# A change to a kernel

A Trainium2 kernel in raw Bass. Each change is traced through the code before it is run; then its result is given, and at the end why.

## The inputs

From the reference program:

~~~python
kernel_name = 'mk_decoder_postln_d4_seqx_r8_9a095b'
~~~

The reference program's inputs, by name, type and shape:

~~~text
x: float32 [16, 128, 128]
ctx_1024: float32 [16, 128, 128]
mask_BxSxS2_ik1: int32 [16, 128, 128]
mask_BxS2_if1: int32 [16, 128]
L0_attn_W_ih: float32 [80, 128]
L0_attn_W_hh: float32 [80, 20]
L0_attn_b_ih: float32 [80]
L0_attn_b_hh: float32 [80]
L0_attn_W_mu: float32 [3, 20]
L0_attn_b_mu: float32 [3]
L0_attn_W_sig: float32 [1, 20]
L0_attn_b_sig: float32 [1]
L0_xattn_Wq: float32 [128, 128]
L0_xattn_bq: float32 [128]
L0_xattn_Wk: float32 [128, 128]
L0_xattn_bk: float32 [128]
L0_xattn_Wv: float32 [128, 128]
L0_xattn_bv: float32 [128]
L0_xattn_Wo: float32 [128, 128]
L0_xattn_bo: float32 [128]
L0_ffn_g_info: float32 [12, 2, 128]
L0_ffn_W_qkv: float32 [128, 384]
L0_ffn_W_proj: float32 [128, 128]
L0_ffn_b_proj: float32 [128]
L1_attn_Wqkv: float32 [384, 128]
L1_attn_bqkv: float32 [384]
L1_attn_Wout: float32 [128, 128]
L1_attn_bout: float32 [128]
L1_attn_gamma: float32 [128]
L1_attn_beta: float32 [128]
L1_xattn_Wq: float32 [128, 128]
L1_xattn_bq: float32 [128]
L1_xattn_Wk: float32 [128, 128]
L1_xattn_bk: float32 [128]
L1_xattn_Wv: float32 [128, 128]
L1_xattn_bv: float32 [128]
L1_ffn_ln1_g: float32 [128]
L1_ffn_ln1_b: float32 [128]
L1_ffn_w1: float32 [512, 128]
L1_ffn_b1: float32 [512]
L1_ffn_ln2_g: float32 [512]
L1_ffn_ln2_b: float32 [512]
L1_ffn_w2: float32 [128, 512]
L1_ffn_b2: float32 [128]
L2_attn_q_w1: float32 [128, 512]
L2_attn_q_b1: float32 [512]
L2_attn_q_w2: float32 [512, 128]
L2_attn_q_b2: float32 [128]
L2_attn_k_w1: float32 [128, 512]
L2_attn_k_b1: float32 [512]
L2_attn_k_w2: float32 [512, 128]
L2_attn_k_b2: float32 [128]
L2_attn_v_w1: float32 [128, 512]
L2_attn_v_b1: float32 [512]
L2_attn_v_w2: float32 [512, 128]
L2_attn_v_b2: float32 [128]
L2_attn_proj_w: float32 [128, 128]
L2_attn_proj_b: float32 [128]
L2_xattn_Wq: float32 [128, 128]
L2_xattn_bq: float32 [128]
L2_xattn_Wk: float32 [128, 128]
L2_xattn_bk: float32 [128]
L2_xattn_Wv: float32 [128, 128]
L2_xattn_bv: float32 [128]
L2_xattn_Wo: float32 [128, 128]
L2_xattn_bo: float32 [128]
L2_ffn_ln1_g: float32 [128]
L2_ffn_ln1_b: float32 [128]
L2_ffn_w1: float32 [512, 128]
L2_ffn_b1: float32 [512]
L2_ffn_ln2_g: float32 [512]
L2_ffn_ln2_b: float32 [512]
L2_ffn_w2: float32 [128, 512]
L2_ffn_b2: float32 [128]
L3_attn_Wq: float32 [128, 128]
L3_attn_bq: float32 [128]
L3_attn_Wk: float32 [128, 8]
L3_attn_bk: float32 [8]
L3_attn_Wv: float32 [128, 8]
L3_attn_bv: float32 [8]
L3_attn_Wo: float32 [128, 128]
L3_attn_bo: float32 [128]
L3_xattn_ln_m_g: float32 [128]
L3_xattn_ln_m_b: float32 [128]
L3_xattn_ln_l_g: float32 [128]
L3_xattn_ln_l_b: float32 [128]
L3_xattn_Wq: float32 [128, 1024]
L3_xattn_Wkv: float32 [128, 2048]
L3_xattn_Wout: float32 [1024, 128]
L3_ffn_Wg: float32 [8, 128]
L3_ffn_W1: float32 [8, 512, 128]
L3_ffn_b1: float32 [8, 512]
L3_ffn_Wo: float32 [128, 256]
L3_ffn_bo: float32 [128]
~~~

## The kernel

This version passes the check below. Parts that the changes do not touch are left out, as marked.

~~~python
import math
from contextlib import ExitStack
import numpy as np
import concourse.bass as bass
from concourse import mybir
F32 = mybir.dt.float32
BF16 = mybir.dt.bfloat16
I32 = mybir.dt.int32
ACT = mybir.ActivationFunctionType
ALU = mybir.AluOpType
AXX = mybir.AxisListType.X
BATCH, TOK, DIM, HEADS = 16, 128, 128, 16
# ... lines 13 to 17 left out
FF = 512
# ... lines 19 to 23 left out
SCALE = 1.0 / math.sqrt(HD)
# ... lines 25 to 43 left out
W_REST = Columns(("x2", 512), ("mqa", 512), ("mqa_turned", 256), ("ff2_up", FF), ("ff2_down", FF))
# ... lines 45 to 50 left out
ROWS = Columns(("g_query", 128), ("lin_g", 128), ("lin_b", 128), ("ff1_bo", 128), ("ff2_g1", 128), ("ff2_b1", 128), ("ff2_g2", FF),
               ("ff2_b2", FF), ("ff2_up", FF), ("ff2_down", 128), ("moe_bo", 128), ("mu_b", 4))
COLS = Columns(("mlp_up", 12), ("mlp_down", 2), ("lat_mg", 1), ("lat_mb", 1), ("lat_lg", 1), ("lat_lb", 1),
               ("ff1_g1", 1), ("ff1_b1", 1), ("ff1_g2", 4), ("ff1_b2", 4))
CONST = Columns(("ident", 128), ("rel", 128), ("tri", 128), ("triT", 128), ("causal", 128),
                ("cos", 128), ("sin", 128), ("headmask", HEADS), ("tilemask", 4), ("foldmask", 4), ("blockmask", 128),
                ("regsel", 128), ("notreg", 1), ("regscale", 1), ("minushalf", 16),
                ("step", 128), ("earlier", 64), ("seqmask", BATCH), ("second", 1))
VAUG = slice(0, 512)
ARENA = 11200
ATT = Columns(("kept", 512), ("x", 128), ("c", 128), ("xcT", 128), ("qT", 128), ("kT", 128),
              ("wide", 512), ("P", 2048), ("PT", 2048), ("O", 128), ("OnT", 128), ("r", 128),
              ("m", 16), ("rec", 16), ("stats", 8), ("mv", 4), ("rstd", 1), ("m2", 4),
              ("regq", REG_ROWS))
QKV_KEPT = ATT.size
KEPT_END = QKV_KEPT + PAIRS * 384
assert KEPT_END + 1792 <= ARENA
MLP_SEQS = 4
MLP_GROUPS = BATCH // MLP_SEQS
MLP_TOK = MLP_SEQS * TOK
MLP = Columns(("kept", 512), ("xT", 2 * MLP_TOK), ("G", 6 * FF))
assert MLP.size <= QKV_KEPT
LAT = Columns(("n", 256), ("nT", 256), ("qT", 1024), ("kT", 2048),
              ("V", 2 * XH * XD), ("P", 2048), ("PT", 2048), ("O", 1024), ("r", 128),
              ("m", 16), ("rec", 16), ("stats", 16), ("mv", 4), ("rstd", 4))
MOE = Columns(("sig", 768), ("t", 1024), ("acc", 512), ("accT", 512), ("base", 256), ("r", 256), ("stats", 12), ("mv", 4),
              ("rstd", 2))
MOE_AT = LAT.at["kT"][0]
assert MOE_AT + MOE.size <= LAT.at["PT"][0]
FF1 = Columns(("xn", 128), ("xnT", 128), ("u", FF), ("uT", FF), ("xb", 128), ("r", 128), ("stats", 18), ("mv", 6),
# ... lines 81 to 87 stand in the diff
LIN_AT = QKV_KEPT + 1344
assert LIN_AT + LIN.size <= ARENA
for c in (ATT, MLP, LAT):
    assert c.size <= ARENA
def decoder(nc, x_tok, x_T, ctx_tok, ctx_T, mask, mask_row, w_early, w_late, w_last, w_rest, bias, cols, rows,
            const, out, last=S_MOE):
    ctx = ExitStack()
    with ctx:
        def sb(name, shape, dt=F32):
            return ctx.enter_context(nc.sbuf_tensor(name, shape, dt))
        def sem(name):
            return ctx.enter_context(nc.semaphore(name))
        x_all = sb("x_all", [128, BATCH, DIM])
        xT_all = sb("xT_all", [128, BATCH, TOK])
        ctx_all = xT_all
        ctxT_all = sb("ctxT_all", [128, BATCH, TOK])
        maskadd = sb("maskadd", [128, BATCH, TOK], BF16)
        WA = sb("WA", [128, max(W_EARLY.size, W_LATE.size)])
        WB = sb("WB", [128, W_REST.size])
        bias3 = sb("bias3", [128, 128 * BIAS_COLS], BF16)
        minus_round = sb("minus_round", [128, 1])
        plus_round = sb("plus_round", [128, 1])
        half_b = sb("half_b", [128, 128], BF16)
        R = sb("R", [128, ROWS.size])
        C = sb("C", [128, CONST.size])
        arena = [sb(f"arena{s}", [128, ARENA]) for s in range(2)]
        ident_b = sb("ident_b", [128, 128], BF16)
        causal_b = sb("causal_b", [128, 128], BF16)
        ones_b = sb("ones_b", [128, 128], BF16)
# ... lines 117 to 119 left out
        small = sb("small", [128, 112])
# ... lines 121 to 131 left out
        ps = [[ctx.enter_context(nc.psum_tensor(f"ps{s}_{k}", [128, 512], F32)) for k in range(4)]
              for s in range(2)]
        ident = C[:, CONST("ident")]
# ... lines 135 to 218 left out
        lin_s = sem("lin_s")
        lin_sm = sem("lin_sm")
        lin_relu = sem("lin_relu")
        lin_tri = sem("lin_tri")
        lin_oT = sem("lin_oT")
        lin_oT_sb = sem("lin_oT_sb")
        lin_o = sem("lin_o")
        lin_div = sem("lin_div")
        lin_on = sem("lin_on")
        lin_on_sb = sem("lin_on_sb")
        lin_yread = sem("lin_yread")
        h_sb = sem("h_sb")
        mid_var = sem("mid_var")
        mid_rstd = sem("mid_rstd")
        f_ready = sem("f_ready")
        f_fold = sem("f_fold")
        f_sums = sem("f_sums")
        f_var = sem("f_var")
        f_rstd = sem("f_rstd")
        f_xb = sem("f_xb")
        f_xn = sem("f_xn")
        f_xnT = sem("f_xnT")
        f_xnT_sb = sem("f_xnT_sb")
        f_up = sem("f_up")
        f_act = sem("f_act")
        f_uT = sem("f_uT")
        f_uT_sb = sem("f_uT_sb")
        f_y = sem("f_y")
# ... lines 247 to 253 stand in the diff
        mlp_ps = sem("mlp_ps")
        mlp_act = sem("mlp_act")
        mlp_out = sem("mlp_out")
        kept_sb = sem("kept_sb")
        w_qk = sem("w_qk")
        w_qk_sb = sem("w_qk_sb")
        w_s = sem("w_s")
        w_m = sem("w_m")
        w_e = sem("w_e")
        w_T = sem("w_T")
        w_Tsb = sem("w_Tsb")
        l_q = sem("l_q")
        l_qsb = sem("l_qsb")
        l_k = sem("l_k")
        l_ksb = sem("l_ksb")
        l_v = sem("l_v")
        l_vsb = sem("l_vsb")
        l_s = sem("l_s")
        l_sub = sem("l_sub")
        l_exp = sem("l_exp")
        l_rec = sem("l_rec")
        l_T = sem("l_T")
        l_Tsb = sem("l_Tsb")
        l_o = sem("l_o")
        l_osb = sem("l_osb")
        l_osum = sem("l_osum")
        ytail_read = sem("ytail_read")
        gate_ps = sem("gate_ps")
# ... lines 282 to 306 left out
        def rstd(pool, wait_sem, done_sem, run, i, s, cols, n=1, d=0):
            pool.wait_ge(wait_sem, nth(run, i, s + d))
            nc.gpsimd.tensor_tensor(v_(s, cols, "rstd", 0, n), v_(s, cols, "mv", 1, 2 * n - 1)[:, ::2] if n > 1
                                    else v_(s, cols, "mv", 1, 1),
                                    cst("minushalf")[:, 0:n], ALU.pow).then_inc(done_sem, 1)
        def stats(dve, s, cols, src, width=128, at=0):
            nc.vector.bn_stats(v_(s, cols, "stats", 0, 6), src)
            dve.drain()
            nc.vector.bn_aggr(v_(s, cols, "mv", at, 2), v_(s, cols, "stats", 0, 6))
# ... lines 316 to 318 left out
        def norm(dve, s, cols, dst, src, at=0):
            return nc.vector.tensor_scalar(dst, src, v_(s, cols, "mv", 2 * at, 1),
                                           v_(s, cols, "rstd", at, 1), ALU.subtract, ALU.mult)
        def norm_affine(dve, s, cols, dst, src, gamma, beta, at=0):
            nc.vector.scalar_tensor_tensor(dst, src, v_(s, cols, "mv", 2 * at, 1), R[:, ROWS(gamma)],
                                           ALU.subtract, ALU.mult)
            dve.drain()
            return nc.vector.scalar_tensor_tensor(dst, dst, v_(s, cols, "rstd", at, 1), R[:, ROWS(beta)],
# ... lines 327 to 342 left out
        def tail_stats(dve, run, i, s, cols, y, x=None):
# ... lines 344 to 346 left out
            stats(dve, s, cols, v_(s, cols, "r")).then_inc(var_ok, 1)
# ... lines 348 to 350 left out
        def transpose_x(pe, sub, i, s, cols, src="x", bank=0):
            pe.wait_ge(staged, nth(staged_run[sub], i, s))
            nc.tensor.transpose(ps[s][bank][:, 0:128], v_(s, cols, src), ident).then_inc(xT_ps, 1)
# ... lines 354 to 378 left out
        def has(n):
            return 0 <= n < BATCH
# ... lines 381 to 404 left out
        def satt_pool(pool, sub, kind):
# ... lines 406 to 421 left out
            def finish(n):
                pool.wait_ge(var_ok, of_run(tail_run[sub], n))
                nc.gpsimd.tensor_tensor(v_(n % 2, ATT, "rstd"), v_(n % 2, ATT, "mv", 1, 1), cst("minushalf")[:, 0:1],
                                        ALU.pow).then_inc(rstd_ok, 1)
            def side(n):
                nc.gpsimd.tensor_scalar(side_of(n), side_T[:, 1, :], cst("seqmask")[:, n:n + 1], None,
                                        ALU.mult).then_inc(side_ok, 1)
            if sub == S_REG:
                pool.wait_ge(sim_mid, 5)
                side(0)
                side(1)
            for k in att_steps():
                if sub == S_MQA and has(k + 1):
                    wides(k + 1)
                if has(k - 2):
                    finish(k - 2)
                    if sub == S_X0 and k - 2 >= BATCH - 2:
                        sim_product(pool, k - BATCH)
                if sub != S_MQA and has(k + 2):
                    wides(k + 2)
                if sub == S_REG and has(k + 4):
                    side(k + 4)
                if sub == S_REG and k in (0, 1):
                    reg_queries(pool, k + 2)
        def satt_pe(pe, sub, kind, W, name, bias_name, mask_kind, out_w=384, out_name=None):
            out_name = out_name or name
            a, st = att_run[sub], st_run[sub]
            def rows(t):
                return slice(32 * t, 32 * t + 32)
            def keys_of(n):
                return kept_of(sub, n, 1) if kind == "kept" else v_(n % 2, ATT, "kT")
            def entered(n):
                if sub == S_X0:
                    pe.wait_ge(var_ok, of_run(tail_run[S_LSTM], BATCH - 2 + n))
# ... lines 456 to 462 stand in the diff
                pe.wait_ge(seq_done, ready(sub, n))
                if n < 2:
                    entered(n)
                nc.tensor.transpose(x_part(sub, n), x_all[:, n, :], ident).then_inc(xT_ps, 1)
            def front_qk(n):
                if kind == "kept":
                    return
                pe.wait_ge(xT_sb, of_run(xt_run[sub], n))
                xT = v_(n % 2, ATT, "xcT")
                parts = [(name, 0, xT), (name, 128, ctxT_all[:, n, :] if kind == "cross" else xT)]
                if sub == S_MQA:
                    parts += [("mqa_turned", 0, xT), ("mqa_turned", 128, xT)]
                for m, (w, of, src) in enumerate(parts):
                    o = ps[n % 2][1][:, 128 * m:128 * m + 128]
                    nc.tensor.matmul(o, W[:, name_cols(w, of, 128)], src, start=True, stop=False,
                                     skip_group_check=True)
                    mm = nc.tensor.matmul(o, bias3[:, BIAS(w, of, 128)], ones_b[:, :], start=False, stop=True,
                                          skip_group_check=True)
                mm.then_inc(qkv_ps, 1)
            def front_v(n):
                if kind == "kept":
                    return
                o = v_part(sub, n)
                nc.tensor.matmul(o, ctxT_all[:, n, :] if kind == "cross" else v_(n % 2, ATT, "xcT"),
                                 W[:, name_cols(name, 256, 128)], start=True, stop=False, skip_group_check=True)
                add_bias(o, bias_name, 256, 128).then_inc(qkv_ps, 1)
            def scores(n):
                z = n % 2
# ... lines 491 to 505 left out
                elif n == 1:
                    if sub == S_MQA:
                        pe.wait_ge(f_var, LIN_STEPS + F1_STEPS + f2_count(BATCH + F2_R - 1))
# ... lines 509 to 576 left out
            def heads_T(n):
                s = n % 2
                pe.wait_ge(oT_sb, of_run(a, n))
                for t in range(GROUPS):
                    mm = nc.tensor.transpose(ps[s][3][:, t * 128:(t + 1) * 128],
                                             v_(s, ATT, "P", OT + 128 * t, 128), ident)
                mm.then_inc(o_ps, 1)
            def turned(n):
                pe.wait_ge(o_sb, of_run(a, n))
                to = ps[(n + 1) % 2][0][:, 256:384]
                if sub != S_REG:
                    nc.tensor.transpose(to, v_(n % 2, ATT, "O"), ident).then_inc(on_ps, 1)
                    return
                pe.wait_ge(reg_om, n + 1)
                nc.tensor.matmul(to, v_(n % 2, ATT, "O"), ident, start=True, stop=False, skip_group_check=True)
# ... lines 592 to 616 left out
            def reg_turn(n):
                pe.wait_ge(reg_e, n + 1)
                nc.tensor.transpose(ps[n % 2][1][:, 128:128 + REG_ROWS], reg_(n, "x")[0:REG_ROWS, :],
                                    ident[0:REG_ROWS, 0:REG_ROWS]).then_inc(reg_T, 1)
# ... lines 621 to 672 left out
        def satt_act(act, sub, kind):
            a, st = att_run[sub], st_run[sub]
            for k in att_steps():
# ... lines 676 to 682 left out
                if has(k):
                    for m, t in enumerate(T_ORDER):
                        act.wait_ge(sT_ps, of_run(st, k, GROUPS, m + 1))
                        nc.scalar.activation(v_(s, ATT, "PT", 512 * t, 512), ps[s][t][:, :], ACT.Exp,
                                             scale=SCALE).then_inc(pT_sb, 1)
# ... lines 688 to 716 left out
                if sub == S_REG and has(n):
                    act.wait_ge(reg_m, n + 1)
                    nc.scalar.activation(reg_(n, "x")[0:REG_ROWS, :], ps[n % 2][1][0:REG_ROWS, 0:128], ACT.Exp,
                                         bias=reg_(n, "m2", 1)[0:REG_ROWS, :], scale=SCALE,
# ... lines 721 to 728 left out
        def satt_dve(dve, sub, kind):
# ... lines 730 to 752 left out
            def divided(n):
# ... lines 754 to 757 left out
                nc.vector.reciprocal(rec, o[:, :, HD:HD + 1].rearrange("p h d -> p (h d)"))
# ... lines 759 to 765 left out
            def added(n):
# ... lines 767 to 772 left out
                stats(dve, n % 2, ATT, r).then_inc(var_ok, 1)
# ... lines 774 to 776 left out
            def reg_masked(n):
                m2 = v_(n % 2, ATT, "m2")
                nc.vector.reciprocal(m2[0:REG_ROWS, 3:4], m2[0:REG_ROWS, 1:2])
# ... lines 780 to 827 left out
        def loads(sp):
# ... lines 829 to 837 left out
            sp.dma_start(R[:, :], rows).then_inc(loaded, 16)
# ... lines 839 to 855 left out
        TERN = (("ff1_up", 0), ("ff1_down", 1), ("ff2_up", 2), ("ff2_down", 3))
# ... lines 857 to 859 left out
        def abs_act(act, n):
# ... lines 861 to 863 left out
            nc.scalar.activation(abs_out[:, 256 * half:256 * half + 256], W_of(name, 256 * half, 256), ACT.Abs,
                                 accum_out=small[:, SUMS[half] + k:SUMS[half] + k + 1])
            act.drain()
            act.sem_inc(w_sum, 1)
        def mean_pe(pe):
            pe.wait_ge(w_sum, 2 * len(TERN))
            for half, at in enumerate(SUMS):
                mm = nc.tensor.matmul(ps[1][1][:, 0:4], ones_f[:, :], small[:, at:at + 4], start=half == 0, stop=half == 1)
# ... lines 872 to 901 left out
        def const_dve(dve):
            dve.wait_ge(const_in, 32)
            nc.vector.tensor_copy(ident_b[:, :], ident)
# ... lines 905 to 907 left out
        def mean_dve(dve, n):
            mean, inv, back = small[:, 4:8], small[:, 8:12], small[:, 12:16]
            if n == 0:
                g = R[:, ROWS("g_query")]
# ... lines 912 to 914 left out
            if n == 1:
                nc.vector.tensor_reduce(small[:, 16:32], gsq[:, :].rearrange("p (h d) -> p h d", d=HD), AXX, ALU.add)
# ... lines 917 to 919 left out
            elif n == 3:
                nc.vector.reciprocal(inv, mean)
            else:
                nc.vector.reciprocal(back, inv).then_inc(w_mean, 1)
# ... lines 924 to 936 left out
        def start_pool(pool):
# ... lines 938 to 958 left out
            nc.gpsimd.tensor_tensor(small[:, 32:48], small[:, 16:32], cst("minushalf"), ALU.pow)
            pool.drain()
            gap()
            g3 = R[:, ROWS("g_query")].rearrange("p (h d) -> p h d", d=HD)
            nc.gpsimd.tensor_tensor(g3, g3, small[:, 32:48].unsqueeze(2).broadcast_to([128, HEADS, HD]), ALU.mult)
            for name, k in TERN:
# ... lines 965 to 971 left out
                quarters(lambda t, r, w: nc.gpsimd.tensor_scalar(t, w, small[:, 8 + k:9 + k], ROUND, ALU.mult, ALU.add))
                quarters(lambda t, r, w: nc.gpsimd.tensor_scalar(t, t, ROUND + 1.0, ROUND - 1.0, ALU.min, ALU.max))
                if k < 2:
                    quarters(lambda t, r, w: nc.gpsimd.tensor_scalar(r, t, -ROUND, small[:, 12 + k:13 + k], ALU.add,
# ... lines 976 to 1006 left out
        def fold_dve(dve, n):
# ... lines 1008 to 1021 left out
            if n == 10:
                dve.wait_ge(f_sums, 4)
                bo = R[:, ROWS("ff1_bo")]
# ... lines 1025 to 1035 left out
        def lstm_pe(pe):
# ... lines 1037 to 1084 left out
            nc.tensor.transpose(ps[0][1][:, 0:16], scan_t[:, 4, :], ident[0:16, 0:16])
            nc.tensor.transpose(ps[0][1][:, 16:32], scan_t[:, 5, :], ident[0:16, 0:16]).then_inc(scan_ps, 1)
        def lstm_act(act):
            for g in range(TOK):
# ... lines 1089 to 1096 left out
                nc.scalar.activation(tanh_c[:, :], cell, ACT.Tanh, scale=0.5).then_inc(cell_tanh, 1)
# ... lines 1098 to 1100 left out
            nc.scalar.activation(scan_t[:, 3, :], scan_t[:, 3, :], ACT.Exp, scale=-1.0).then_inc(scan_exp, 1)
        def lstm_dve(dve):
# ... lines 1103 to 1123 left out
            nc.vector.tensor_tensor(z, ms_bank[0:BATCH, :].rearrange("p (t n) -> p t n", n=4),
                                    R[0:BATCH, ROWS("mu_b")].unsqueeze(1).broadcast_to([BATCH, TOK, 4]), ALU.add)
# ... lines 1126 to 1147 left out
        def pos_pool(pool):
# ... lines 1149 to 1158 left out
            def body(i, ahead):
                for s in range(2):
                    rstd(pool, mid_var, mid_rstd, mid_run[S_LSTM], i, s, ATT)
                for s in range(2):
                    rstd(pool, var_ok, rstd_ok, tail_run[S_LSTM], i, s, ATT)
# ... lines 1164 to 1166 left out
        def pos_act(act):
            def front(i, d):
                for s in range(2):
# ... lines 1170 to 1175 left out
                    nc.scalar.activation(v_(s, ATT, "P", 0, 128), v_(s, ATT, "P", 0, 128), ACT.Exp,
                                         scale=mu_cols[:, 1, bass.ds(b, 1)]).then_inc(pos_w, 1)
# ... lines 1178 to 1188 left out
        def pos_pe(pe):
            with pe.Fori(0, PAIRS) as i:
                for s in range(2):
                    pe.wait_ge(pos_masked, nth(0, i, s))
                    nc.tensor.transpose(ps[s][0][:, 0:128], v_(s, ATT, "P", 128, 128), ident).then_inc(pos_T, 1)
# ... lines 1194 to 1198 left out
        def pos_dve(dve):
# ... lines 1200 to 1204 left out
            def body(i, ahead):
                for s in range(2):
                    dve.wait_ge(pos_sq, nth(0, i, s))
                    nc.vector.tensor_scalar(v_(s, ATT, "mv", 1, 1), v_(s, ATT, "m2", 0, 1), 1e-24, None,
                                            ALU.max).then_inc(mid_var, 1)
                for s in range(2):
                    dve.wait_ge(mid_rstd, nth(mid_run[S_LSTM], i, s))
                    dve.wait_ge(y_ps, nth(tail_run[S_LSTM], i, s))
                    nc.vector.scalar_tensor_tensor(v_(s, ATT, "r"), ps[s][1][:, 0:128], v_(s, ATT, "rstd"),
                                                   x_of(i, s), ALU.mult, ALU.add)
                    dve.drain()
                    stats(dve, s, ATT, v_(s, ATT, "r")).then_inc(var_ok, 1)
# ... lines 1217 to 1230 left out
        def sim_turn(pe, g, bank):
            pe.wait_ge(seq_done, ready(S_REG, 4 * g + 3))
            for q in range(4):
                mm = nc.tensor.transpose(bank[:, 128 * q:128 * q + 128], x_all[:, 4 * g + q, :], ident)
# ... lines 1235 to 1255 left out
        def sim_pe(pe):
# ... lines 1257 to 1266 left out
            nc.tensor.transpose(sim_bank[0:16, 0:128], small[:, 48:64], ident).then_inc(sim_rows, 1)
            pe.wait_ge(sim_mid, 2)
            nc.tensor.transpose(sim_bank[0:2, 128:144], small[0:16, 64:66], ident[0:16, 0:16]).then_inc(sim_rows, 1)
            pe.wait_ge(sim_mid, 3)
            nc.tensor.matmul(sim_bank[:, 144:146], ones_f[0:2, :], small[0:2, 68:70], start=True, stop=True,
                             skip_group_check=True).then_inc(sim_rows, 1)
            pe.wait_ge(sim_mid, 4)
            for side in range(2):
                mm = nc.tensor.transpose(sim_bank[:, 256 + 128 * side:384 + 128 * side],
                                         sides[:, side, :, :].rearrange("p t c -> p (t c)"), ident)
# ... lines 1277 to 1309 left out
        def sim_product(pool, g):
# ... lines 1311 to 1313 left out
            nc.gpsimd.tensor_tensor(heads(sim_(g, "dot")), heads(sim_(g, "q")),
                                    R[:, ROWS("g_query")].unsqueeze(1).broadcast_to([128, 4, 128]),
# ... lines 1316 to 1333 left out
        def sim_dve(dve):
# ... lines 1335 to 1339 left out
            def cosines(h):
# ... lines 1341 to 1343 left out
                nc.vector.reciprocal(y, y)
# ... lines 1345 to 1361 left out
            sim = small[:, 48:64]
# ... lines 1363 to 1366 left out
            nc.vector.tensor_reduce(small[0:16, 64:65], sim_bank[0:16, REG:TOK], AXX, ALU.max)
            nc.vector.tensor_reduce(small[0:16, 65:66], sim_bank[0:16, REG:TOK], AXX, ALU.min)
            dve.drain()
            nc.vector.tensor_scalar(small[0:16, 65:66], small[0:16, 65:66], -1.0, None, ALU.mult).then_inc(sim_mid, 1)
            dve.wait_ge(sim_rows, 2)
            nc.vector.tensor_reduce(small[0:2, 67:68], sim_bank[0:2, 128:144], AXX, ALU.max)
            dve.drain()
            nc.vector.tensor_scalar(small[0:2, 68:70], ident[0:2, 0:2], small[0:2, 67:68], None, ALU.mult).then_inc(sim_mid, 1)
            dve.wait_ge(sim_rows, 3)
            nc.vector.tensor_copy(small[:, 70:72], sim_bank[:, 144:146])
            dve.drain()
            nc.vector.tensor_tensor(small[:, 72:73], small[:, 70:71], small[:, 71:72], ALU.add)
            dve.drain()
            nc.vector.reciprocal(small[:, 73:74], small[:, 72:73])
            dve.drain()
            nc.vector.tensor_scalar(sim, sim, small[:, 71:72], small[:, 73:74], ALU.add, ALU.mult)
            dve.drain()
            pos = small[:, 80:96]
# ... lines 1385 to 1393 left out
            nc.vector.tensor_scalar(small[:, 96:112], pos4[:, 0, :], 1.0, None, ALU.add)
            dve.drain()
            nc.vector.tensor_copy(pos4[:, 0, :], small[:, 96:112])
# ... lines 1397 to 1406 left out
        def wide_pool(pool):
# ... lines 1408 to 1417 left out
            def body(i, ahead):
                if ahead:
                    stage(i, 2)
                for s in range(2):
                    rstd(pool, var_ok, rstd_ok, tail_run[S_X1], i, s, ATT)
            pairs(pool, stage, body)
        def wide_pe(pe):
            ones3 = ones_b[:, :]
            def front_x(i, d):
                for s in range(2):
                    pe.wait_ge(staged, nth(staged_run[S_X1], i, s + d))
                    nc.tensor.transpose(ps[s][2][:, 0:128], v_(s, ATT, "x"), ident).then_inc(xT_ps, 1)
# ... lines 1430 to 1441 left out
            def body(i, ahead):
# ... lines 1443 to 1449 left out
                for s in range(2):
                    pe.wait_ge(w_e, nth(0, i, s))
                    nc.tensor.transpose(ps[s][3][:, 0:128], v_(s, ATT, "P", 0, 128), ident).then_inc(w_T, 1)
# ... lines 1453 to 1464 left out
        def wide_act(act):
# ... lines 1466 to 1473 left out
            def body(i, ahead):
                for s in range(2):
                    act.wait_ge(w_m, nth(0, i, s))
                    nc.scalar.activation(v_(s, ATT, "P", 0, 128), ps[s][2][:, 0:128], ACT.Exp, scale=WSCALE,
# ... lines 1478 to 1488 left out
        def wide_dve(dve):
            with dve.Fori(0, PAIRS) as i:
# ... lines 1491 to 1496 left out
                for s in range(2):
                    dve.wait_ge(w_e, nth(0, i, s))
                    nc.vector.reciprocal(v_(s, ATT, "m2", 3, 1), v_(s, ATT, "m2", 1, 1))
# ... lines 1500 to 1504 left out
                    stats(dve, s, ATT, v_(s, ATT, "r")).then_inc(var_ok, 1)
# ... lines 1506 to 1508 left out
        F1_STEPS = F1_X + BATCH + F1_R
# ... lines 1510 to 1516 left out
        def ff1_pool(pool):
            def with_bias(n):
                pool.wait_ge(seq_done, ready(S_FF1, n))
                nc.gpsimd.tensor_tensor(f1_(n, "xb"), x_all[:, n, :], R[:, ROWS("ff1_bo")], ALU.add).then_inc(f_xb, 1)
            pool.wait_ge(f_fold, 8)
            for k in f1_steps():
# ... lines 1523 to 1525 left out
                pool.wait_ge(f_var, LIN_STEPS + f1_count(k))
                nc.gpsimd.tensor_tensor(f1_(k, "rstd", 0, taken), f1_(k, "mv", 1, 2 * taken - 1)[:, ::2],
# ... lines 1528 to 1530 left out
        def ff1_pe(pe):
            def turned_u(n):
                pe.wait_ge(f_act, n + 1)
                for t in range(4):
                    mm = nc.tensor.transpose(ps[n % 2][1][:, 128 * t:128 * t + 128], f1_(n, "u", 128 * t, 128), ident)
                mm.then_inc(f_uT, 1)
            def up(n):
# ... lines 1538 to 1541 left out
                add_bias(o, "ff1_up").then_inc(f_up, 1)
            def turned_x(n):
                pe.wait_ge(f_xn, n + 1)
                nc.tensor.transpose(ps[n % 2][2][:, 0:128], f1_(n, "xn"), ident).then_inc(f_xnT, 1)
            def down(n):
                pe.wait_ge(f_uT_sb, n + 1)
                if n + 2 >= BATCH:
                    pe.wait_ge(f_var, LIN_STEPS + f1_count(n - 1))
# ... lines 1550 to 1564 left out
        def ff1_act(act):
            for k in f1_steps():
# ... lines 1567 to 1570 left out
                if 0 <= n < BATCH:
                    act.wait_ge(f_up, n + 1)
                    nc.scalar.activation(f1_(n, "u"), ps[n % 2][0][:, :], ACT.Gelu).then_inc(f_act, 1)
                n = k + F1_XN
                if 0 <= n < BATCH:
                    act.wait_ge(f_xnT, n + 1)
                    nc.scalar.activation(f1_(n, "xnT"), ps[n % 2][2][:, 0:128], ACT.Identity,
                                         bias=bcols[:, COLS("ff1_b1")], scale=bcols[:, COLS("ff1_g1")]).then_inc(f_xnT_sb, 1)
        def ff1_dve(dve):
            for k in f1_steps():
                now, was = k, k - 1
                taken = 1 if k < 0 else 2 if k == 0 else 3
                if 0 <= k < BATCH:
                    dve.wait_ge(f_act, k + 1)
                    nc.vector.bn_stats(f1_(now, "stats", 6, 6), f1_(k, "u"))
                n = k + F1_X
                if 0 <= n < BATCH:
                    dve.wait_ge(seq_done, ready(S_FF1, n))
                    nc.vector.bn_stats(f1_(now, "stats", 0, 6), x_all[:, n, :])
                if k > -F1_X:
                    dve.wait_ge(f_rstd, LIN_STEPS + f1_count(was))
                n = k + F1_XN
                if 0 <= n < BATCH:
                    nc.vector.tensor_scalar(f1_(n, "xn"), x_all[:, n, :], f1_(was, "mv", 0, 1), f1_(was, "rstd", 0, 1),
                                            ALU.subtract, ALU.mult).then_inc(f_xn, 1)
                n = k - F1_R
                if 0 <= n < BATCH:
                    dve.wait_ge(f_y, BATCH + n + 1)
                    dve.wait_ge(f_xb, BATCH + n + 1)
                    nc.vector.scalar_tensor_tensor(f1_(n, "r"), ps[n % 2][3][:, 0:128], f1_(was, "rstd", 1, 1),
                                                   f1_(n, "xb"), ALU.mult, ALU.add)
                n = k - F1_OUT
                if 0 <= n < BATCH:
                    nc.vector.tensor_scalar(x_all[:, n, :], f1_(n, "r"), f1_(was, "mv", 4, 1), f1_(was, "rstd", 2, 1),
                                            ALU.subtract, ALU.mult).then_inc(seq_done, 1)
                n = k - F1_R
                if 0 <= n < BATCH:
                    dve.drain()
                    nc.vector.bn_stats(f1_(now, "stats", 12, 6), f1_(n, "r"))
                if k > BATCH:
                    continue
                dve.drain()
                for m in range(taken):
                    nc.vector.bn_aggr(f1_(now, "mv", 2 * m, 2), f1_(now, "stats", 6 * m, 6))
                dve.drain()
                v = f1_(now, "mv", 1, 2 * taken - 1)[:, ::2]
                nc.vector.tensor_scalar(v, v, LN_EPS, None, ALU.add).then_inc(f_var, 1)
        F2_X, F2_H, F2_IN, F2_N, F2_R, F2_OUT = 3, 2, 1, 1, 2, 3
        f2_beta = ps[1][3]
        def f2_(n, name, of=0, width=None):
            c = FF2(name, of, width)
            return arena[n % 2][:, QKV_KEPT + c.start:QKV_KEPT + c.stop]
        def f2_steps():
            return range(-F2_X, BATCH + F2_OUT)
        def f2_count(k):
            return k + F2_X + 1
        def f2_scales(k):
            return k + F2_H + 1
        def ff2_pool(pool):
            for k in f2_steps():
                if k < BATCH + F2_R:
                    taken = 1 if k < 0 else 2 if k < F2_R else 3
                    pool.wait_ge(f_var, LIN_STEPS + F1_STEPS + f2_count(k))
                    nc.gpsimd.tensor_tensor(f2_(k, "rstd", 0, taken), f2_(k, "mv", 1, 2 * taken - 1)[:, ::2],
                                            cst("minushalf")[:, 0:taken], ALU.pow).then_inc(f_rstd, 1)
                if has(k):
                    pool.wait_ge(g_mid, k + 1)
                    nc.gpsimd.tensor_tensor(f2_(k, "n"), f2_(k, "n"), R[:, ROWS("ff2_g2")], ALU.mult).then_inc(g_gain, 1)
                    pool.wait_ge(seq_done, ready(S_FF2, k))
                    nc.gpsimd.tensor_tensor(f2_(k, "xb"), x_all[:, k, :], R[:, ROWS("ff2_down")], ALU.add).then_inc(f_xb, 1)
# ... lines 1641 to 1647 stand in the diff
                for t in range(4):
                    mm = nc.tensor.transpose(ps[1][n % 2][:, 128 * t:128 * t + 128], f2_(n, "n", 128 * t, 128), ident)
                mm.then_inc(f_uT, 1)
            def down(n):
                pe.wait_ge(f_uT_sb, BATCH + n + 1)
                y, nbT = ps[1][2][:, 128 * (n % 2):128 * (n % 2) + 128], f2_(n, "nbT").bitcast(BF16)
                for t in range(4):
                    mm = nc.tensor.matmul(y, nbT[:, 128 * t:128 * t + 128], tern_down[:, t, :], start=t == 0, stop=t == 3,
                                          skip_group_check=True)
                mm.then_inc(f_y, 1)
            def turned_h(n):
# ... lines 1659 to 1669 stand in the diff
            for k in f2_steps():
                n = k - 1
                if has(n):
                    act.wait_ge(f_var, LIN_STEPS + F1_STEPS + f2_count(n))
                    nc.scalar.activation(f2_(n, "n"), f2_(n, "u"), ACT.Identity, scale=-1.0,
                                         bias=f2_(n, "mv", 2, 1)).then_inc(g_mid, 1)
                n = k - F2_R
                if has(n):
                    act.wait_ge(f_uT, BATCH + n + 1)
                    nc.scalar.activation(f2_(n, "nbT").bitcast(BF16), ps[1][n % 2][:, :], ACT.Identity, scale=-1.0,
# ... lines 1680 to 1687 stand in the diff
                    nc.scalar.activation(f2_(n, "h"), f2_(n, "h"), ACT.Identity, bias=plus_round[:, 0:1],
                                         scale=f2_(k, "scale", 0, 1)).then_inc(f_xn, 1)
                n = k - F2_N
                if has(n):
                    act.wait_ge(g_scale, f2_scales(k))
                    nc.scalar.activation(f2_(n, "n"), f2_(n, "n"), ACT.Identity, bias=plus_round[:, 0:1],
                                         scale=f2_(k, "scale", 1, 1)).then_inc(g_n, 1)
                n = k + F2_H
                if has(n):
# ... lines 1697 to 1711 stand in the diff
                if k > -F2_X:
                    dve.wait_ge(f_rstd, LIN_STEPS + F1_STEPS + f2_count(was))
# ... lines 1714 to 1725 stand in the diff
                                                   ALU.mult, ALU.add)
                if has(n):
                    dve.wait_ge(g_gain, n + 1)
                    nc.vector.scalar_tensor_tensor(f2_(n, "n"), f2_(n, "n"), f2_(was, "rstd", 1, 1), f2_beta[:, :],
                                                   ALU.mult, ALU.subtract)
                if has(r):
                    dve.wait_ge(f_y, 2 * BATCH + r + 1)
                    dve.wait_ge(f_xb, 2 * BATCH + r + 1)
                    nc.vector.scalar_tensor_tensor(f2_(r, "r"), ps[1][2][:, 128 * (r % 2):128 * (r % 2) + 128],
                                                   f2_(was, "back", 1, 1), f2_(r, "xb"), ALU.mult, ALU.add)
                dve.drain()
                if has(h):
                    nc.vector.tensor_reduce(f2_(now, "peak", 0, 1), f2_(h, "h"), AXX, ALU.max, apply_absolute_value=True)
                if has(n):
                    nc.vector.tensor_reduce(f2_(now, "peak", 1, 1), f2_(n, "n"), AXX, ALU.max, apply_absolute_value=True)
                if has(out):
                    nc.vector.tensor_scalar(x_all[:, out, :], f2_(out, "r"), f2_(was, "mv", 4, 1), f2_(was, "rstd", 2, 1),
                                            ALU.subtract, ALU.mult).then_inc(seq_done, 1)
                a, b = (0 if has(h) else 1), (2 if has(n) else 1)
                if a < b:
                    dve.drain()
                    nc.vector.tensor_scalar(f2_(now, "unit", a, b - a), f2_(now, "peak", a, b - a), 1e-5, 1.0 / 127.0,
                                            ALU.max, ALU.mult)
                if has(r):
# ... lines 1750 to 1758 stand in the diff
                for m in range(taken):
                    nc.vector.bn_aggr(f2_(now, "mv", 2 * m, 2), f2_(now, "stats", 6 * m, 6))
                dve.drain()
                v = f2_(now, "mv", 1, 2 * taken - 1)[:, ::2]
                nc.vector.tensor_scalar(v, v, LN_EPS, None, ALU.add).then_inc(f_var, 1)
        LIN_STEPS = BATCH + 1
        ACT_BANKS, DVE_BANKS = (1, 2, 3), (0,)
        s_bank, qkv_bank, x_bank, oT_bank, o_bank = ps[1], ps[0][3], ps[0][2], ps[0][1], ps[0][0]
        def lin_(n, name, of=0, width=None):
            c = LIN(name, of, width)
            return arena[n % 2][:, LIN_AT + c.start:LIN_AT + c.stop]
        def lin_PT(t):
            c = LIN("PT", 512 * (t % 2), 512)
            return arena[t // 2][:, LIN_AT + c.start:LIN_AT + c.stop]
        def lin_V(n):
            return arena[n % 2][:, VAUG].rearrange("p (h d) -> p h d", h=HEADS)
        def lin_steps():
            return range(-3, BATCH + 4)
        def lin_count(k):
            return k - 1
        def lin_moments(k):
            return (0 if seq(k - 2) else 1), (2 if seq(k - 3) else 1)
        def seq(n):
            return 0 <= n < BATCH
        def lin_pool(pool):
            for k in lin_steps():
                n = k + 1
                if seq(n):
# ... lines 1787 to 1796 left out
                if a < b:
                    pool.wait_ge(f_var, lin_count(k))
                    nc.gpsimd.tensor_tensor(lin_(k, "rstd", a, b - a), lin_(k, "mv", 2 * a + 1, 2 * (b - a) - 1)[:, ::2],
                                            cst("minushalf")[:, 0:b - a], ALU.pow).then_inc(f_rstd, 1)
                n = k - 2
                if seq(n):
                    nc.gpsimd.tensor_tensor(lin_(n, "xb"), x_all[:, n, :], R[:, ROWS("lin_b")], ALU.add).then_inc(f_xb, 1)
        def lin_pe(pe):
# ... lines 1805 to 1817 left out
            def turned_o(n):
                pe.wait_ge(lin_oT_sb, n + 1)
                for t in range(GROUPS):
                    mm = nc.tensor.transpose(o_bank[:, 128 * t:128 * t + 128], lin_(n, "OT", 128 * t, 128), ident)
# ... lines 1822 to 1836 left out
            def normed_T(n):
# ... lines 1838 to 1840 left out
                nc.tensor.transpose(x_bank[:, 0:128], lin_(n, "O"), ident).then_inc(lin_on, 1)
# ... lines 1842 to 1860 left out
            def turned_x(n):
# ... lines 1862 to 1866 left out
                nc.tensor.transpose(oT_bank[:, 0:128], x_all[:, n, :], ident).then_inc(lin_xT, 1)
# ... lines 1868 to 1910 left out
        def lin_dve(dve):
            o_heads = o_bank[:, :].rearrange("p (h d) -> p h d", d=PAD)
            for k in lin_steps():
# ... lines 1914 to 1923 left out
                if seq(r):
                    dve.wait_ge(f_xb, r + 1)
                    nc.vector.scalar_tensor_tensor(lin_(r, "r"), lin_(r, "yg"), lin_(k - 1, "rstd", 0, 1), lin_(r, "xb"),
# ... lines 1927 to 1933 left out
                if seq(y):
                    dve.wait_ge(f_y, y + 1)
                    nc.vector.bn_stats(lin_(k, "stats", 0, 6), y_bank)
# ... lines 1937 to 1941 left out
                if seq(r):
                    nc.vector.bn_stats(lin_(k, "stats", 6, 6), lin_(r, "r"))
                if seq(o):
                    nc.vector.reciprocal(lin_(o, "rec"), lin_(o, "rec"))
                if seq(y):
                    nc.vector.bn_aggr(lin_(k, "mv", 0, 2), lin_(k, "stats", 0, 6))
# ... lines 1948 to 1952 left out
                if seq(r):
                    nc.vector.bn_aggr(lin_(k, "mv", 2, 2), lin_(k, "stats", 6, 6))
                if seq(y):
                    nc.vector.scalar_tensor_tensor(lin_(y, "yg"), y_bank, lin_(k, "mv", 0, 1), R[:, ROWS("lin_g")],
                                                   ALU.subtract, ALU.mult).then_inc(lin_yread, 1)
                if seq(done):
                    nc.vector.tensor_scalar(x_all[:, done, :], lin_(done, "r"), lin_(k - 1, "mv", 2, 1),
                                            lin_(k - 1, "rstd", 1, 1), ALU.subtract, ALU.mult).then_inc(seq_done, 1)
                a, b = lin_moments(k)
                dve.drain()
                if a < b:
                    v = lin_(k, "mv", 2 * a + 1, 2 * (b - a) - 1)[:, ::2]
                    nc.vector.tensor_scalar(v, v, LN_EPS, None, ALU.add).then_inc(f_var, 1)
# ... lines 1966 to 1972 left out
        def mlp_pe(pe):
            def front(g):
                if g > 0:
                    pe.wait_ge(group_T_sb, MLP_GROUPS + g)
                for q in range(MLP_SEQS):
                    mm = nc.tensor.transpose(xT_bank[:, 128 * q:128 * q + 128], x_all[:, MLP_SEQS * g + q, :], ident)
# ... lines 1979 to 2013 left out
        def mlp_act_(act):
# ... lines 2015 to 2018 left out
            for g in range(MLP_GROUPS):
                for n in range(12):
# ... lines 2021 to 2024 left out
                    nc.scalar.activation(mlp_G(n), up_banks[k % 3][:, :], ACT.Gelu,
# ... lines 2026 to 2044 left out
        XSCALE = 1.0 / math.sqrt(XD)
# ... lines 2046 to 2057 left out
        def lat_pool(pool):
# ... lines 2059 to 2065 left out
            def tail(i, s):
                z = (s + 1) % 2
                rstd(pool, var_ok, rstd_ok, tail_run[S_LAT], i, z, LAT, 1, s - 1 - z)
# ... lines 2069 to 2076 left out
            def step(i, s, before=True, after=True, ahead=True):
# ... lines 2078 to 2081 left out
                if ahead:
                    rstd(pool, mid_var, mid_rstd, mid_run[S_LAT], i, s, LAT, 2, 2)
# ... lines 2084 to 2091 left out
            for s in range(2):
                rstd(pool, mid_var, mid_rstd, mid_run[S_LAT], 0, s, LAT, 2)
# ... lines 2094 to 2099 left out
        def lat_pe(pe):
            def turn(i, s, d):
                z = (s + d) % 2
                pe.wait_ge(h_sb, nth(0, i, s + d))
                for k in range(2):
                    mm = nc.tensor.transpose(chunk_bank("n")[:, 128 * k:128 * k + 128], v_(z, LAT, "n", 128 * k, 128), ident)
# ... lines 2106 to 2140 left out
            def turned(i, s, u):
                for x in range(2):
                    pe.wait_ge(l_sub, nth(0, i, s, 8, 2 * u + x + 1))
                    for c in range(4):
                        mm = nc.tensor.transpose(score_bank(u, x)[:, 128 * c:128 * c + 128],
                                                 P_of(s, u, x)[:, 128 * c:128 * c + 128], ident)
# ... lines 2147 to 2240 left out
        def lat_act(act):
            def queries(i, s, d, hf):
                z = (s + d) % 2
                act.wait_ge(l_q, nth(0, i, s + d, 2, hf + 1))
                nc.scalar.activation(v_(z, LAT, "qT", 512 * hf, 512), chunk_bank(f"q{hf}")[:, :], ACT.Copy,
                                     scale=-XSCALE).then_inc(l_qsb, 1)
            def exps(i, s, d, u):
                z = (s + d) % 2
                for x in range(2):
                    act.wait_ge(l_exp, nth(0, i, s + d, 8, 2 * u + x + 1))
                    for j in range(2):
                        at = 4 * u + 2 * x + j
                        nc.scalar.activation(P_of(z, u, x)[:, 256 * j:256 * j + 256],
                                             score_bank(u, x)[:, 256 * j:256 * j + 256], ACT.Exp, scale=-1.0,
# ... lines 2255 to 2288 left out
        def lat_dve(dve):
            def moments(i, s, d):
                z = (s + d) % 2
                stat, mv = v_(z, LAT, "stats"), v_(z, LAT, "mv")
                nc.vector.bn_stats(stat[:, 0:6], x_at(ctx_all, i, s + d))
                nc.vector.bn_stats(stat[:, 6:12], x_at(x_all, i, s + d))
# ... lines 2295 to 2326 left out
            def inverse(i, s, d, u, x):
# ... lines 2328 to 2330 left out
                nc.vector.reciprocal(rec, rec).then_inc(l_rec, 1)
# ... lines 2332 to 2336 left out
            def tail(s):
                z = (s + 1) % 2
                dve.drain()
                stats(dve, z, LAT, v_(z, LAT, "r")).then_inc(var_ok, 1)
# ... lines 2341 to 2420 left out
        def moe_pe(pe):
            def turn(n, at=0):
# ... lines 2423 to 2425 left out
                return nc.tensor.transpose(ex_bank[:, 128 * at:128 * at + 128], x_all[:, n, :], ident)
# ... lines 2427 to 2438 left out
            def sums_T(n):
# ... lines 2440 to 2442 left out
                for k in range(2):
                    mm = nc.tensor.transpose(ey_bank[:, 128 * k:128 * k + 128], moe_("acc", n, 256)[:, 128 * k:128 * k + 128],
                                             ident)
# ... lines 2446 to 2473 left out
        def moe_act(act):
# ... lines 2475 to 2477 left out
            def choices(g):
                act.wait_ge(gate_sub, g + 1)
                nc.scalar.activation(choice[:, 32:64], choice[:, 0:32], ACT.Sigmoid)
                nc.scalar.activation(choice[:, 64:96], choice[:, 0:32], ACT.Sigmoid, scale=-1.0).then_inc(gate_exp, 1)
# ... lines 2482 to 2503 left out
        def moe_dve(dve):
# ... lines 2505 to 2512 left out
            def route(g, piece):
# ... lines 2514 to 2527 left out
                elif piece == 3:
                    dve.wait_ge(gate_exp, g + 1)
                    nc.vector.reciprocal(down, down)
# ... lines 2531 to 2534 left out
                elif piece == 5:
                    nc.vector.reciprocal(top, top)
# ... lines 2537 to 2555 left out
                elif piece == 15:
                    nc.vector.reciprocal(top, top)
# ... lines 2558 to 2568 left out
            def base(n):
                nc.vector.scalar_tensor_tensor(moe_("base", n, 128), R[:, ROWS("moe_bo")], comb_sum[:, n:n + 1],
                                               x_all[:, n, :], ALU.mult, ALU.add)
            def added(n):
# ... lines 2573 to 2576 left out
                nc.vector.bn_stats(moe_("stats", n, 6), r)
            def moments(n):
                dve.drain()
                mv = moe_("mv", n, 2)
                nc.vector.bn_aggr(mv, moe_("stats", n, 6))
                dve.drain()
                nc.vector.tensor_scalar(mv[:, 1:2], mv[:, 1:2], LN_EPS, None, ALU.add).then_inc(var_ok, 1)
            def normed(n):
                dve.wait_ge(rstd_ok, of_run(tail_run[S_MOE], n))
                nc.vector.tensor_scalar(x_all[:, n, :], moe_("r", n, 128), moe_("mv", n, 2)[:, 0:1], moe_("rstd", n, 1),
# ... lines 2587 to 2611 left out
        def moe_pool(pool):
            def finish(n):
                pool.wait_ge(var_ok, of_run(tail_run[S_MOE], n))
                nc.gpsimd.tensor_tensor(moe_("rstd", n, 1), moe_("mv", n, 2)[:, 1:2], cst("minushalf")[:, 0:1],
# ... lines 2616 to 2774 left out
def constants():
# ... lines 2776 to 2780 left out
    row = p.astype(np.float32)
    put("ident", np.eye(128))
    put("rel", row[None, :] / (row[:, None] + np.float32(1)))
# ... lines 2784 to 2788 left out
    freqs = theta[:, None] * row[None, :]
# ... lines 2790 to 2803 left out
    put("step", np.broadcast_to((row + 1) / np.float32(TOK), (128, 128)))
# ... lines 2805 to 2884 left out
~~~

## The check

Each version is built for the chip and then run in the instruction-level simulator with its race detector on. The run must end, and the outputs must be finite and agree with the reference within bounds. A version can fail by a data race, a semaphore race, a deadlock, NaN or inf, wrong values, a read of memory that it has not written, or a refusal by the build. The simulator fills memory that was never written with NaN and refuses most reads of bytes that still belong to an earlier tile.

## Change 1, to the kernel above

~~~diff
--- before.py
+++ after.py
@@ -81,7 +81,7 @@
               ("rstd", 3))
 assert QKV_KEPT + FF1.size <= ARENA
 FF2 = Columns(("h", 128), ("hbT", 64), ("u", FF), ("n", FF), ("nbT", FF // 2), ("xb", 128), ("r", 128), ("stats", 18),
-              ("mv", 6), ("rstd", 3), ("peak", 2), ("unit", 2), ("scale", 2), ("back", 2))
+              ("mv", 6), ("rstd", 3), ("peak", 2), ("unit", 2), ("scale", 2), ("back", 2), ("diag", 128))
 assert QKV_KEPT + FF2.size <= ARENA
 LIN = Columns(("xT", 128), ("e", 256), ("f", 256), ("wide", 512), ("PT", 1024), ("OT", 512), ("O", 128), ("OnT", 128),
               ("rec", 16), ("xb", 128), ("yg", 128), ("r", 128), ("stats", 12), ("mv", 4), ("rstd", 2))
@@ -247,7 +247,8 @@
         g_mid = sem("g_mid")
         g_gain = sem("g_gain")
         g_scale = sem("g_scale")
-        g_in = sem("g_in")
+        g_row = sem("g_row")
+        g_diag = sem("g_diag")
         g_n = sem("g_n")
         group_T = sem("group_T")
         group_T_sb = sem("group_T_sb")
@@ -456,7 +457,7 @@
                 elif sub == S_X2 and n == 1:
                     pe.wait_ge(y_read, of_run(st_run[S_SELF2], BATCH - 2))
                 elif sub == S_MQA and n == 0:
-                    pe.wait_ge(g_in, BATCH)
+                    pe.wait_ge(f_act, 2 * BATCH)
             def front_x(n):
                 if kind == "kept":
                     return
@@ -1641,7 +1642,15 @@
         def ff2_pe(pe):
             def up(n):
                 pe.wait_ge(f_xnT_sb, BATCH + n + 1)
+                if n > 1:
+                    pe.wait_ge(f_act, BATCH + n - 1)
                 nc.tensor.matmul(ps[0][n % 2][:, :], f2_(n, "hbT").bitcast(BF16), tern_up[:, :], start=True,
+                                 stop=False)
+            def up_bias(n):
+                if n == 0:
+                    pe.wait_ge(g_row, 1)
+                pe.wait_ge(g_diag, n + 1)
+                nc.tensor.matmul(ps[0][n % 2][:, :], f2_(n, "diag"), R[:, ROWS("ff2_up")], start=False,
                                  stop=True).then_inc(f_up, 1)
             def turned_n(n):
                 pe.wait_ge(g_n, n + 1)
@@ -1659,11 +1668,14 @@
                 pe.wait_ge(f_xn, BATCH + n + 1)
                 nc.tensor.transpose(ps[0][2][:, 128 * (n % 2):128 * (n % 2) + 128], f2_(n, "h"), ident).then_inc(f_xnT, 1)
             for k in f2_steps():
+                if has(k - F2_R):
+                    turned_n(k - F2_R)
                 if has(k + F2_IN):
                     up(k + F2_IN)
                 if has(k - F2_R):
-                    turned_n(k - F2_R)
                     down(k - F2_R)
+                if has(k + F2_IN):
+                    up_bias(k + F2_IN)
                 if has(k + F2_H):
                     turned_h(k + F2_H)
         def ff2_act(act):
@@ -1680,8 +1692,9 @@
                                          bias=plus_round[:, 0:1]).then_inc(f_uT_sb, 1)
                 n = k + F2_IN
                 if has(n):
-                    act.wait_ge(g_in, n + 1)
-                    nc.scalar.activation(f2_(n, "u"), f2_(n, "u"), ACT.Gelu).then_inc(f_act, 1)
+                    act.wait_ge(f_up, BATCH + n + 1)
+                    nc.scalar.activation(f2_(n, "u"), ps[0][n % 2][:, :], ACT.Gelu,
+                                         scale=f2_(k - 1, "back", 0, 1)).then_inc(f_act, 1)
                 n = k + F2_H
                 if has(n):
                     act.wait_ge(g_scale, f2_scales(k))
@@ -1697,15 +1710,16 @@
                     act.wait_ge(f_xnT, BATCH + n + 1)
                     nc.scalar.activation(f2_(n, "hbT").bitcast(BF16), ps[0][2][:, 128 * (n % 2):128 * (n % 2) + 128],
                                          ACT.Identity, bias=minus_round[:, 0:1]).then_inc(f_xnT_sb, 1)
+                    nc.scalar.activation(f2_(n, "diag"), ident, ACT.Copy,
+                                         scale=f2_(k, "scale", 0, 1)).then_inc(g_diag, 1)
         def ff2_dve(dve):
             nc.vector.tensor_copy(f2_beta[:, :], R[:, ROWS("ff2_b2")])
+            row = R[:, ROWS("ff2_up")]
+            nc.vector.tensor_scalar(row, row, small[:, 10:11], None, ALU.mult).then_inc(g_row, 1)
             for k in f2_steps():
                 now, was = k, k - 1
                 taken = 1 if k < 0 else 2 if k < F2_R else 3
-                h, u_in, n, r, out = k + F2_H, k + F2_IN, k - F2_N, k - F2_R, k - F2_OUT
-                if has(k):
-                    dve.wait_ge(f_act, BATCH + k + 1)
-                    nc.vector.bn_stats(f2_(now, "stats", 6, 6), f2_(k, "u"))
+                h, n, r, out = k + F2_H, k - F2_N, k - F2_R, k - F2_OUT
                 if has(k + F2_X):
                     dve.wait_ge(seq_done, ready(S_FF2, k + F2_X))
                     nc.vector.bn_stats(f2_(now, "stats", 0, 6), x_all[:, k + F2_X, :])
@@ -1714,12 +1728,6 @@
                 if has(h):
                     nc.vector.scalar_tensor_tensor(f2_(h, "h"), x_all[:, h, :], f2_(was, "mv", 0, 1),
                                                    R[:, ROWS("ff2_g1")], ALU.subtract, ALU.mult)
-                if has(u_in):
-                    dve.wait_ge(f_up, BATCH + u_in + 1)
-                    if u_in >= 2:
-                        dve.wait_ge(g_mid, u_in - 1)
-                    nc.vector.scalar_tensor_tensor(f2_(u_in, "u"), ps[0][u_in % 2][:, :], f2_(was, "back", 0, 1),
-                                                   R[:, ROWS("ff2_up")], ALU.mult, ALU.add).then_inc(g_in, 1)
                 if has(h):
                     dve.drain()
                     nc.vector.scalar_tensor_tensor(f2_(h, "h"), f2_(h, "h"), f2_(was, "rstd", 0, 1), R[:, ROWS("ff2_b1")],
@@ -1750,9 +1758,12 @@
                     nc.vector.bn_stats(f2_(now, "stats", 12, 6), f2_(r, "r"))
                 if a < b:
                     dve.drain()
-                    nc.vector.reciprocal(f2_(now, "scale", a, b - a), f2_(now, "unit", a, b - a)).then_inc(g_scale, 1)
                     nc.vector.tensor_tensor(f2_(now, "back", a, b - a), f2_(now, "unit", a, b - a), small[:, 14 + a:14 + b],
                                             ALU.mult)
+                    nc.vector.reciprocal(f2_(now, "scale", a, b - a), f2_(now, "unit", a, b - a)).then_inc(g_scale, 1)
+                if has(k):
+                    dve.wait_ge(f_act, BATCH + k + 1)
+                    nc.vector.bn_stats(f2_(now, "stats", 6, 6), f2_(k, "u"))
                 if k >= BATCH + F2_R:
                     continue
                 dve.drain()
~~~

### Trace

1. Hunks in order.
 - FF2 gains a column block `("diag", 128)`.
 - `g_in` goes; `g_row` and `g_diag` come.
 - The S_MQA n == 0 entry waits `f_act` 2*BATCH instead of `g_in` BATCH.
 - `ff2_pe`: `up(n)` gains a wait on `f_act` and leaves its group open. `up_bias(n)` closes it in ps[0][n % 2] from `diag` and R "ff2_up". The loop order becomes turned_n, up, down, up_bias, turned_h.
 - `ff2_act`: Gelu now reads ps[0][n % 2], scaled by `back`, and waits `f_up`. ACT also writes `diag`.
 - `ff2_dve`: scales the "ff2_up" row in place and drops the `u_in` block with its waits on `f_up` and `g_mid`. `back` moves before `scale`, and bn_stats of `u` with its `f_act` wait moves to after `g_scale`.

2. Space. FF2 was 128+64+512+512+256+128+128+18+6+3+2+2+2+2 = 1763 columns and becomes 1891. The passing assert `KEPT_END + 1792 <= ARENA`, with 3072 columns of kept pairs, bounds QKV_KEPT at 6336. The FF2 assert therefore holds. The new columns 1763..1890 lie past FF1 (1563 columns) and overlap LIN "f" (1728..1983 relative to QKV_KEPT), whose phase precedes FF1 in the `f_var` count.

3. Arithmetic. `diag[k,m] = ident[k,m]*scale[k]`, so the added matmul gives scale[m]*row[n], with row multiplied by small[10]. `mean_dve` puts inv at 8:12 and back = 1/inv at 12:16, so index 2 gives small[10] and small[14]. Gelu's scale is back = unit*small[14]. Then back*scale*small[10]*row = row. The values agree with the old bias add.

4. PSUM reuse. For n = 2, `up(2)` waits f_act BATCH+1, which is Gelu 0, the last reader of ps[0][0]. For n = 15 it waits BATCH+14, which is Gelu 13, on bank ps[0][1]. `start=True` is on the first matmul only, and the other groups opened between up and up_bias go to ps[1][2]. The up banks are safe, and the S_MQA entry wait covers all sixteen Gelu reads.

5. Do the engines deadlock?
 - Step k = 2: PE turned_n(0) needs g_n from ACT step 1. up(3) needs Gelu 1 (ACT step 0) and hbT 3 (ACT step 1). down(0) needs f_uT_sb, the second operation of ACT step 2. up_bias(3) needs g_diag 4 from ACT step 1.
 - ACT's Gelu 3 follows f_uT_sb, and its g_scale wait needs DVE step 2, which needs f_y from down(0).
 - DVE's f_act wait for Gelu k is met in ACT step k-1.
 - First trip: Gelu 0 at ACT step -1 needs up_bias(0), fed by ACT step -2.
 No cycle exists.

6. Operands. `ACT.Copy` with a [128,1] scale is the new form; the printed Copy uses a float. By the Trainium skill's ScalarE page, scale may be a per-partition pointer. Whether the builder treats Copy differently is not visible. The fp32 diag matmul into fp32 PSUM has legal shapes: K = 128, M = 128, N = 512, one bank.

7. Is `back` complete when g_scale fires? `back` is issued before the reciprocal that increments, and the VectorE queue is strict FIFO. The ACT reader of `f2_(k - 1, "back")` at step k has already waited g_scale for step k-1. This looks sound, though the Trainium skill does not spell out completion order for two independent VectorE operations.

8. Which orders went away with the removed block? `dve.wait_ge(f_up, BATCH + u_in + 1)` in step k tied DVE to up(k+1), hence to f_xnT_sb, hence to ACT's finished work on h(k+1). `h`, `scale` and `back` are indexed by parity, so h(n+2) overwrites h(n). The question is what now holds DVE back before it rewrites them.

9. DVE by hand, early trips.
 - k = -3: stats of x 0, then f_var 1.
 - k = -2: waits f_rstd for -3, writes h(0) in arena[0], then peak, unit, back and scale in arena[0]; g_scale 1; f_var.
 - k = -1: waits f_rstd for -2, writes h(1) in arena[1]; g_scale 2. `has(-1)` is false, so there is no f_act wait. n = -2 is out of range, so there is no g_gain wait.
 - k = 0: waits seq_done for x 3 (incremented by DVE itself in S_X2) and f_rstd for -1, then writes `f2_(2, "h")`, the same arena[0] bytes as h(0).
 The pool's f_rstd at -3, -2 and -1 follows f_var only; its g_mid wait is under `if has(k)`. So no wait of DVE up to here depends on any FF2 work of ACT or PE.

10. Who else uses arena[0] h? ACT step -2, after g_scale 1, rounds `f2_(0, "h")` in place and increments f_xn. PE then reads it in turned_h(0). Neither is ordered before DVE's h(2) write at k = 0. Formerly DVE waited f_up for u_in = 0 at k = -1, which closed exactly this. The same step also rewrites `scale` and `back` in arena[0]. ACT reads scale(-2) for h(0) and for diag(0), and Gelu 0 reads `f2_(-2, "back")`. The new `dve.wait_ge(f_act, BATCH + k + 1)` at k = 0 stands after all these writes.

11. At k = 1, DVE knows Gelu 0 is done (ACT step -1). The rounding of h(1) comes after that Gelu in ACT step -1, and f_rstd for step 0 precedes the pool's g_mid wait. So h(3) over h(1) is also unordered. At k = 2, DVE has passed g_gain for n = 0, which follows g_mid from ACT step 1, so all of ACT step 0 is complete; h(4) over h(2) is ordered. Middle and last trips are safe the same way. The hole is in the start-up trips k = 0 and 1.

12. Weighing. The new PSUM waits, counts and arithmetic hold. The fault is the removed `f_up` wait: DVE's k = 0 writes of h(2), scale and back race with ACT's and PE's accesses for sequence 0. No semaphore orders them on any schedule, so the race detector should report it. A refusal of Copy with a pointer scale is a lesser possibility. The forecast is a data race.

Verdict before the run: it fails with a data race (chance of passing: 10 in 100).

### Result

The version failed with a data race.

~~~text
RaceCondition: Single-core race (core 0)
WRITE(arena0) without proper synchronization with prior op READ(arena0) which is PE instruction #6458, but this WRITE is only synchronized with PE instructions through #6457.
Prior Instruction I-9766 :  PE Matmult wait:S[f_xn]>=17 out=[dt.float32@ps0_2_set:[[512, 128], [1, 128]]] in=[dt.float32@C_set:[[1403, 128], [1, 128]], dt.float32@arena0_set+6273:[[11200, 128], [1, 128]]] start_tensor_calc=True stop_tensor_calc=True is_transpose=True tile_size=(128, 128) tile_position=(0, 0)  update:S[f_xnT]++1
Current Instruction I-21030 : DVE TensorScalarPtr wait:S[f_rstd]>=40 out=[dt.float32@arena0_set+6273:[[11200, 128], [1, 128]]] in=[dt.float32@x_all_set+256:[[2048, 128], [1, 128]], dt.float32@arena1_set+8019:[[11200, 128], [1, 1]], dt.float32@R_set+512:[[2564, 128], [1, 128]]] op0=AluOpType.subtract reverse0=False op1=AluOpType.mult reverse1=False apply_transpose=False is_tensor_scalar_addr=False is_scalar_tensor_tensor=True is_tensor_tensor_scan=False negate_second_output=False 
~~~

## Trying a fix

Step 10 found it: instruction I-9766 is turned_h(0) reading `h` at arena0+6273, and I-21030 is DVE's k = 0 write of h(2), holding only f_rstd>=40. Moving the step's `f_act` wait ahead of that write also covers its rewrites of `scale` and `back`.

~~~diff
--- before.py
+++ after.py
@@ -1726,4 +1726,6 @@
                 if k > -F2_X:
                     dve.wait_ge(f_rstd, LIN_STEPS + F1_STEPS + f2_count(was))
+                if has(k):
+                    dve.wait_ge(f_act, BATCH + k + 1)
                 if has(h):
                     nc.vector.scalar_tensor_tensor(f2_(h, "h"), x_all[:, h, :], f2_(was, "mv", 0, 1),
@@ -1763,5 +1765,4 @@
                     nc.vector.reciprocal(f2_(now, "scale", a, b - a), f2_(now, "unit", a, b - a)).then_inc(g_scale, 1)
                 if has(k):
-                    dve.wait_ge(f_act, BATCH + k + 1)
                     nc.vector.bn_stats(f2_(now, "stats", 6, 6), f2_(k, "u"))
                 if k >= BATCH + F2_R:
~~~

Gelu k follows `up_bias(k)`, hence diag k, hbT k, turned_h(k) and the rounding of h(k), so every old reader is done before DVE step k writes. Gelu k needs DVE only through step k - 2, so no deadlock should follow. The likeliest remaining risk is a second fault: Gelu 2 overwriting `u` right after ACT reads it, or a left-out line. A pass is likely. Chance of passing: 83 in 100.

The patched version failed with a data race.

~~~text
RaceCondition: Single-core race (core 0)
WRITE(arena0) without proper synchronization with prior op READ(arena0) which is Activation instruction #1395, but this WRITE is only synchronized with Activation instructions through #1394.
Prior Instruction I-15673 : ACT Activation wait:S[f_var]>=41 out=[dt.float32@arena0_set+6977:[[11200, 128], [1, 512]]] in=[dt.float32@arena0_set+6465:[[11200, 128], [1, 512]], dt.float32@arena0_set+8021:[[11200, 128], [1, 1]], -1, 0] func=ActivationFunctionType.Identity  update:S[g_mid]++1
Current Instruction I-15675 : ACT Activation wait:S[f_up]>=19 out=[dt.float32@arena0_set+6465:[[11200, 128], [1, 512]]] in=[dt.float32@ps0_0_set:[[512, 128], [1, 512]], 0, dt.float32@arena0_set+8034:[[11200, 128], [1, 1]], 0] func=ActivationFunctionType.Gelu  update:S[f_act]++1
~~~

### A second try, on top of the first

The first fault is gone: the `h` race no longer appears, and another that it hid now shows. I-15673 is `g_mid` for n = 0, f_var>=41, reading `u` at arena0+6465. I-15675 waits f_up>=19 = 16 + 2 + 1, so it is Gelu 2, which writes those 512 columns in the same ACT step k = 1. The change moved the writing of `u` from DVE to ACT and dropped DVE's `g_mid` wait of u_in - 1. Queue order does not satisfy the detector. For n >= 3, f_up follows down(n - 3), whose f_uT_sb comes after g_mid(n - 2); at n = 2 no such down exists. A repair can let ACT see count n - 1 of `g_mid` before Gelu n, as the old line did for DVE.

~~~diff
--- before.py
+++ after.py
@@ -1694,4 +1694,6 @@
                 if has(n):
                     act.wait_ge(f_up, BATCH + n + 1)
+                    if n >= 2:
+                        act.wait_ge(g_mid, n - 1)
                     nc.scalar.activation(f2_(n, "u"), ps[0][n % 2][:, :], ACT.Gelu,
                                          scale=f2_(k - 1, "back", 0, 1)).then_inc(f_act, 1)
~~~

The read of u(n - 2) raises `g_mid` to n - 1 earlier in the same ACT step, so the wait is always met and cannot deadlock. DVE's bn_stats of that `u` already precedes it through f_var. Nbt, hbT, diag and the PSUM banks are each ordered through PE when recounted. What remains is the numbers, the phase after FF2 and left-out lines; a pass is likely. Chance of passing: 84 in 100.

The patched version passed the check.

The pass confirms that both races are cured and that the build takes `ACT.Copy` with a pointer scale; it was not run on a chip. The moved `f_act` wait over-orders: writing `h` needs only `f_xnT`, so its overlap with Gelu k is given up, while `back` does need `f_act` at k = 0; from k = 1 on, `g_gain` orders that rewrite. The `g_mid` wait is needed at n = 2 alone.

## Why change 1 failed

Engines run in parallel and synchronise only through semaphores: the Trainium skill's architecture page states the rule that decides the first fault. Before the change, DVE's `f_up` wait for `u_in` = 0 at k = -1 stood behind `up(0)`, its `f_xnT_sb` wait and so `turned_h(0)`. The old `f_act` wait at the head of step k gave the same order; the change moved it behind the writes, and the first patch puts it back ahead of them.

A chip could be harmed too: h(2) could replace h(0) before PE reads it (not run).

The second fault lies within one engine. The detector does not take ACT's queue order as proof that a read has ended before the next instruction overwrites its bytes; a wait on a completed count or an explicit drain must come first. Before the change DVE wrote `u`, and its own `g_mid` wait gave that order. Nothing run here shows that a chip would overwrite `u` before that read ended; the added wait makes the order certain.

The trace in hindsight. The forecast was right. Steps 8 to 10 decided it: they took the lost `f_up` wait to the k = 0 write of h(2) over h(0). Step 6 left the `ACT.Copy` with a pointer scale in doubt; the patched version keeps it, so the build accepts it. Step 7 rested on the order of two VectorE operations; the patched version keeps `back` before the incrementing reciprocal, and the check accepts that. Step 10's other overwrites, `scale` and `back` at k = 0, are ordered in the patched version by the moved `f_act` wait, as is step 11's h(3) over h(1), by `f_act` >= 18. Step 12 put the fault on the removed `f_up` wait alone and missed that moving the `f_act` wait was the other half. The dropped `g_mid` wait before `u` is rewritten was not traced, and the second run failed on it.

To carry over. When a change removes a block with its waits, or moves a wait past a write, list every buffer reuse that those waits ordered, directly or indirectly, also where the write moves to the engine that reads, and run the first trips of the pipelined loop, where waits guarded by `has(...)` are not yet active.
